# A change to a kernel

A Trainium2 kernel in raw Bass. Each change is traced through the code before it is run; then its result is given, and at the end why.

## The inputs

From the reference program:

~~~python
kernel_name = 'mk_adj_ffn_d1_adj_r2_63d396'
~~~

The reference program's inputs, by name, type and shape:

~~~text
x: float32 [8, 1024, 128]
adj: int32 [8, 1024, 1024]
L0_gnn_W: float32 [256, 128]
L0_gnn_b: float32 [128]
L0_ffn_route_id: int32 [64]
L0_ffn_Wi: float32 [256, 128]
L0_ffn_bi: float32 [256]
L0_ffn_Wr: float32 [2, 16, 256, 256]
L0_ffn_br: float32 [2, 16, 256]
L0_ffn_Ws: float32 [2, 1, 256, 256]
L0_ffn_bs: float32 [2, 1, 256]
L0_ffn_Wo: float32 [128, 256]
L0_ffn_bo: float32 [128]
~~~

## The kernel

This version passes the check below. Parts that the changes do not touch are left out, as marked.

~~~python
from contextlib import ExitStack
import concourse.bass as bass
from concourse import mybir
F32 = mybir.dt.float32
BF16 = mybir.dt.bfloat16
F16 = mybir.dt.float16
F32R = mybir.dt.float32r
I32 = mybir.dt.int32
U32 = mybir.dt.uint32
ALU = mybir.AluOpType
ACT = mybir.ActivationFunctionType
AX_X = mybir.AxisListType.X
P = 128
# ... lines 14 to 21 left out
SPLITS = 3
# ... lines 23 to 26 left out
HALF = 13
# ... lines 28 to 43 left out
TURN_OF = {p: q for q, p in enumerate(TURN_POS)}
# ... lines 45 to 55 left out
def gnn_ffn_program(nc, x, adj, gnn_W, gnn_b, route_id, Wi, bi, Wr, br, Ws, bs, Wo, bo, out):
    B, N, C = x.shape
    IT = N // P
    T = B * IT
    TT = IT - HUBS
    COLS = TT * P
    CW = COLS // CHUNKS
    HID = Wi.shape[0]
    HC = HID // P
    L, NE = Wr.shape[0], Wr.shape[1]
    E1 = NE + 1
    NB = L * NE + L + 1
    NG = len(CAPS)
    BANK = 512
    SMALL = 7 + 2 * SPLITS
    TABROW = N + P
    WROW = HC * HID
    NW = L * E1
    ROWS = NG * TT
# ... lines 75 to 81 left out
    assert NW == 34 and HC == 2 and L == 2 and WIDE[0] == TT and Q_LEFT == NT - 1
# ... lines 83 to 149 left out
    out_t = out.rearrange("b (t p) c -> b p t c", p=P)
    out_rows = out.rearrange("b (t p) c -> (b t) p c", p=P)
    tables = [nc.dram_tensor(f"feature_table{b}", [TABROW, C], F32, kind="Internal").ap() for b in range(B)]
    folded = nc.dram_tensor("folded_weights", [L * E1, P, WROW], F32, kind="Internal").ap()
    wr_t = Wr.rearrange("l e (j p) d -> (l e) p j d", p=P)
    ws_t = Ws.rearrange("l s (j p) d -> (l s) p j d", p=P)
    with ExitStack() as ctx:
        def sb(name, shape, dt=F32):
            return ctx.enter_context(nc.sbuf_tensor(name, shape, dt))
        def pb(name, shape, dt=F32):
            return ctx.enter_context(nc.psum_tensor(name, shape, dt))
# ... lines 161 to 165 left out
        before = sb("before", [P, P], BF16)
        onesb = sb("onesb", [P, P], BF16)
# ... lines 168 to 193 left out
        left_max = sb("left_max", [P, C])
        left_split = sb("left_split", [P, PARTS, C], F32R)
        gw = sb("gw", [P, 2, C])
        bias_rows = sb("bias_rows", [SPLITS, 2, 2, C], BF16)
        wiT = sb("wiT", [P, HID])
        woT = sb("woT", [P, HC, C])
        tile_bias = sb("tile_bias", [P, HC, L * T + 1])
        key = sb("key", [NB, L])
        route_row = sb("route_row", [1, T], BF16)
        route_f = sb("route_f", [1, 2, T])
        route = sb("route", [1, T], I32)
        route_in = sb("route_in", [1, T], I32)
        xs = sb("xs", [P, 4, IT, C])
        rstd = sb("rstd", [P, 2, T + 2 * IT])
        shift = sb("shift", [P, 2, T + 2 * IT])
# ... lines 209 to 214 left out
        xn = sb("xn", [P, IT, C])
        xsplit = sb("xsplit", [P, 2, PARTS, IT, C], F32R)
# ... lines 217 to 222 left out
        acc = sb("acc", [P, 8 * C])
# ... lines 224 to 229 left out
        zeros = sb("zeros", [P, C])
        floor = sb("floor", [P, 2, HUBS])
        gath = sb("gath", [P, TOPK, C])
        score = sb("score", [P, HUBS, N], F16)
        half_max = sb("half_max", [P, C])
        hub = sb("hub", [P, HUBS, C])
        hubT = sb("hubT", [P, HUBS, C])
        xnT = sb("xnT", [P, IT, C])
        h0 = sb("h0", [P, IT, C])
        h0T = xnT
        hT = sb("hT", [P, 2, HC, IT, P])
# ... lines 241 to 246 left out
        bias_raw, bias_rest, bias_last, bias_sum = (
            acc[0:SPLITS, i * 2 * C:(i + 1) * 2 * C].rearrange(
                "p (v c) -> p v c", v=2) for i in range(4))
        pick = aggT[0:NB, 0:L * T + 1]
        wsI = xs[:, 3, :, :].rearrange("p t c -> p (t c)").rearrange("p (l w) -> p l w", l=L)
        hT_flat = hT[:, :, :, :, :].rearrange("p a j t c -> p (a j t c)")
        NIN = 8
        NST = 8
        w_in = [hT_flat[:, i * HC * HID:(i + 1) * HC * HID].rearrange("p (j d) -> p j d", j=HC) for i in range(NIN)]
        wi_in = xnT[:, 0:HC, :]
        wo_in = xnT[:, HC:2 * HC, :].rearrange("p a c -> p (a c)")
        bias_in = xnT[0:NB, 2 * HC:3 * HC, :].rearrange("p a c -> p (a c)")
        slot_ps = [pb(f"slot_ps{i}", [P, 2 * BANK]) for i in range(2)]
        prep_ps = [pb(f"prep_ps{i}", [P, 1024], BF16) for i in range(2)]
        ffn_ps = [pb(f"ffn_ps{i}", [P, BANK]) for i in range(2)]
        ffn_b = [p[:, :].bitcast(BF16) for p in ffn_ps]
# ... lines 263 to 317 left out
        s_h0c = sem("s_h0c")
        s_in = sem("s_in")
        s_inr = sem("s_inr")
        s_l = [sem(f"s_l{l}") for l in range(L)]
        s_r = [sem(f"s_r{l}") for l in range(L)]
        s_w = [sem(f"s_w{i}") for i in range(IT)]
        s_o = sem("s_o")
        s_y = sem("s_y")
        s_out = [sem(f"s_out{i}") for i in range(2)]
# ... lines 327 to 349 left out
        r_w = [sem(f"r_w{l}") for l in range(L)]
# ... lines 351 to 364 left out
        r_l = [sem(f"r_l{l}") for l in range(L)]
        r_r = [sem(f"r_r{l}") for l in range(L)]
# ... lines 367 to 370 left out
        def at(table, p):
            return [i for i, place_ in enumerate(table) if place_ == p]
# ... lines 373 to 383 left out
        def ahead(s, p, many):
            n = (s - 1) * NT + TURN_OF[p] + many if p in TURN_OF else -1
# ... lines 386 to 388 left out
        def wait_ranks(eng, b, g):
            eng.wait_ge(s_q, 2 * IT * b + 2 * (g + 1))
            if b == 0:
                eng.wait_ge(s_qhalf, g + 1)
        def wait_folded_turn(eng, n):
            b, q = divmod(n, NT)
            if q == Q_LEFT:
                eng.wait_ge(s_agg, b + 1)
            else:
                eng.wait_ge(s_max, b * (NT - 1) + q + 1)
# ... lines 399 to 403 left out
        def bank_uses():
            masks = [(p, 0, "mask", i) for i, p in enumerate(MASK_PE)]
            weights = [(p, 1, "weight", m) for m, p in enumerate(WEIGHTS_AT)]
            return [u[2:] for u in sorted(masks + weights)]
        USES = bank_uses()
        def bank(use):
            return USES.index(use) % 2
        def wait_bank(eng, use):
            i = USES.index(use) - 2
            if i >= 0:
                kind, n = USES[i]
                if kind == "mask":
                    eng.wait_ge(s_turn[n % MASKS], 16 * (n // MASKS + 1))
                else:
                    eng.wait_ge(s_wfold, n + 1)
        def raw_weight(m):
            return ws_t[m] if m < L else wr_t[m - L]
        def turns(n):
# ... lines 422 to 428 stand in the diff
            eng.reg_mov(dma, 0)
# ... lines 430 to 435 stand in the diff
                        with eng.If(is_over > 0):
                            eng.reg_add(one, one, 1)
                            eng.reg_add(dma, dma, 16)
                            body(b * IT + HUBS + i, b, one, dma)
        @block.sync
        def _(sp):
            def load_x(b):
                if b == 3:
                    sp.wait_ge(s_wfold, NW)
                if b > 3:
                    sp.wait_ge(s_y, 2 * (b - 3))
                sp.dma_start(xs[:, b % 4, :, :], x_t[b]).then_inc(s_x[b % 2], 16)
            def load_adj(b, q):
                sp.dma_start(adj_sb[:, q % 4, :], adj_t[b * IT + ORDER[q]]).then_inc(s_adj[q % 4], 16)
# ... lines 450 to 457 left out
            sp.dma_start(bias_in[0:L * NE], br.rearrange("l e h -> (l e) h")).then_inc(s_small, 16)
            sp.dma_start(bias_in[L * NE:L * NE + L], bs.rearrange("l s h -> (l s) h")).then_inc(s_small, 16)
            sp.dma_start(bias_in[NB - 1:NB], bi.rearrange("(a n) -> a n", a=1)).then_inc(s_small, 16)
            sp.dma_start(gw[:, :, :], gnn_W.rearrange("(j p) d -> p j d", p=P)).then_inc(s_small, 16)
            for p in range(SPLITS):
                for which, vector in enumerate((gnn_b, bo)):
                    sp.dma_start(bias_raw[p:p + 1, which, :], vector.rearrange("(a n) -> a n", a=1)
                                 ).then_inc(s_small, 16)
            sp.dma_start(route_in[:, :], route_id.rearrange("(a n) -> a n", a=1)).then_inc(s_small, 16)
            for s, p in positions():
# ... lines 468 to 507 left out
                        sp.wait_ge(s_slot, (s - 2) * NT + Q_ORDERED + 1)
                    sp.dma_start_transpose(left_at[:, :, :], mask[:, left_place(s - 1), :]).then_inc(s_leftturn, 16)
                for m in weights_at(s, p, 1):
                    if m + NIN < NW:
                        sp.wait_ge(s_wT, m + 1)
                        sp.dma_start(w_in[m % NIN], raw_weight(m + NIN)).then_inc(s_wload[m % NIN], 16)
                if 0 <= k < B:
                    for i in at(LAYER_ACT[0], p - 1):
                        e = sp.value_load(route[0:1, k * IT + i:k * IT + i + 1], min_val=0, max_val=NE)
                        sp.wait_ge(s_r[0], k * IT + i + 1)
                        sp.dma_start(wst[:, i, :], folded[bass.ds(e + E1, 1)].rearrange("a p w -> (a p) w")
                                     ).then_inc(s_w[i], 16)
                    if k + 1 < B:
                        for i in at(LAYER_ACT[1], p - 1):
# ... lines 522 to 532 stand in the diff
                e = sp.value_load(route[0:1, bass.ds(t, 1)], min_val=0, max_val=NE)
                for l in range(L):
                    sp.dma_start(wst[:, l, :], folded[bass.ds(e + l * E1, 1)].rearrange("a p w -> (a p) w")
                                 ).then_inc(r_w[l], 16)
                sp.wait_ge(s_const, CONSTS)
                sp.wait_ge(r_y, one)
# ... lines 539 to 545 stand in the diff
            pool.memset(onesb[:, :], 1.0).then_inc(s_memset, 1)
            pool.wait_ge(s_memset, 2)
            pool.affine_select(out=ident[:, :], in_=ident[:, :], compare_op=ALU.not_equal, fill=1.0,
                               base=0, pattern=[[-1, P]], channel_multiplier=1).then_inc(s_memset, 1)
            pool.affine_select(out=before[:, :], in_=onesb[:, :], compare_op=ALU.is_gt, fill=0.0,
                               base=0, pattern=[[1, P]], channel_multiplier=-1).then_inc(s_memset, 1)
            pool.affine_select(out=earlier[:, :], in_=onesb[:, :], compare_op=ALU.is_gt, fill=0.0,
                               base=0, pattern=[[1, P]], channel_multiplier=-1).then_inc(s_const, 1)
            pool.memset(of_tile[:, :], 0.0).then_inc(s_memset, 1)
            pool.memset(edge[:, 0:1], 0.0).then_inc(s_places, 1)
            pool.memset(edge[:, 1:2], -float(NONE)).then_inc(s_places, 1)
            pool.wait_ge(s_memset, 5)
            for g in range(NG):
                pool.affine_select(out=of_tile[:, :], in_=of_tile[:, :], compare_op=ALU.not_equal, fill=1.0,
# ... lines 560 to 595 left out
            def gather(b, j):
                part, signal = (0, s_gathA) if j < HALF else (1, s_gathB)
# ... lines 598 to 601 left out
                if j == HALF * part and b > 0:
                    pool.wait_ge(s_redA if part == 0 else s_hub, b)
# ... lines 604 to 644 left out
            for s, p in positions():
                n = ahead(s, p, POOL_AHEAD)
                if n is not None and n % NT in POOL_HOT:
# ... lines 648 to 664 left out
            def tile_again(t, b, one, dma):
# ... lines 666 to 671 left out
            again(pool, tile_again)
        @block.scalar
        def _(act):
# ... lines 675 to 677 left out
            def normalise(to, source, t):
                return act.activation(to, source, ACT.Identity, bias=shift[:, 0, t], scale=rstd[:, 0, t])
            def finish(k, p):
                if p == XT_ACT:
                    act.wait_ge(s_leftmax, k + 1)
                    for g in range(2):
                        act.wait_ge(s_nT, 3 * k + g + 1)
                        act.activation(xnT[:, 4 * g:4 * g + 4, :].rearrange("p t c -> p (t c)"),
                                       ffn_ps[1 - g][:, :], ACT.Copy).then_inc(s_nTc, 1)
                if p == HUBT_ACT:
                    act.wait_ge(s_nT, 3 * k + 3)
                    act.activation(hubT[:, :, :].rearrange("p t c -> p (t c)"), ffn_ps[1][:, 0:HUBS * C],
                                   ACT.Copy).then_inc(s_nTc, 1)
                for g in at(H0_AT, p):
                    if k > 0:
                        act.wait_ge(s_out[g], 16 * k)
                    act.wait_ge(s_norm, k + 3)
                    act.wait_ge(s_leftidx, k + 1)
                    for i in range(4 * g, 4 * g + (4 if k < B - 1 else 2)):
                        t = (k + 2) * IT + i
                        ins = act.activation(h0[:, i, :], xs[:, k % 4, i, :], ACT.Identity, bias=shift[:, 1, t:t + 1],
                                             scale=rstd[:, 1, t:t + 1])
                    ins.then_inc(s_h0, 1)
                for g in at(TURN_ACT, p):
                    act.wait_ge(s_h0T, 2 * k + g + 1)
                    act.activation(h0T[:, 4 * g:4 * g + 4, :].rearrange("p t c -> p (t c)"),
                                   ffn_ps[1 - g][:, :], ACT.Copy).then_inc(s_h0c, 1)
                for i in at(W_ACT, p):
# ... lines 706 to 712 stand in the diff
                        for j in range(HC):
                            ins = act.activation(hT[:, 1 - l, j, i, :], ffn_ps[(i + 1) % 2][:, j * P:(j + 1) * P],
                                                 ACT.Relu, bias=tile_bias[:, j, l * T + k * IT + i:l * T + k * IT + i + 1])
                        ins.then_inc(s_r[l], 1)
            def prepare(s, p):
                for jt in at(RANK_ACT[s > 0], p):
                    for c in range(CHUNKS if s > 0 else 1):
                        act.wait_ge(s_rank, 2 * IT * s + 2 * jt + c + 1)
                        if jt == 0 and c == 0 and s >= 2:
                            act.wait_ge(s_agg, s - 1)
                            act.wait_ge(s_totals, 16 * (s - 1))
                        act.activation(rank[:, s % 2, jt, c * CW:(c + 1) * CW], prep_f[c][:, 0:CW],
                                       ACT.Copy, bias=float(NONE)).then_inc(s_q, 1 if s > 0 else 2)
                for n in at(XN_AT[s > 0], p):
# ... lines 727 to 731 left out
                    for i in range(2 * n, 2 * n + 2):
                        t = s * IT + i
                        ins = normalise(xn[:, i, :], xs[:, s % 4, i, :], slice(t, t + 1))
# ... lines 735 to 742 left out
            def distance(n):
# ... lines 744 to 751 left out
                act.activation(away[:, i % AWAYS, 0:wide * P], rank[:, b % 2, g, 0:wide * P],
                               ACT.Square, bias=ranks[:, r - 1:r], scale=-1.0).then_inc(s_away, 1)
            def one_hot(n):
# ... lines 755 to 759 left out
                if r == 1:
                    wait_ranks(act, b, g)
                    act.activation(onehot[:, unit(n), 0:wide * P], rank[:, b % 2, g, 0:wide * P],
                                   ACT.Relu, bias=ranks[:, 1:2], scale=-1.0).then_inc(s_acthot, 1)
                else:
                    i = b * len(SQUARED) + SQUARED.index(q)
                    act.wait_ge(s_away, i + 1)
                    act.activation(onehot[:, unit(n), 0:wide * P], away[:, i % AWAYS, 0:wide * P],
                                   ACT.Relu, bias=1.0, scale=-1.0).then_inc(s_acthot, 1)
# ... lines 769 to 778 left out
            for s, p in positions():
# ... lines 780 to 806 left out
                if n is not None and n % NT in ACT_HOT:
                    one_hot(n)
                n = ahead(s, p, ACT_AHEAD + 1)
                if n is not None and n % NT in SQUARED:
                    distance(n)
            def tile_again(t, b, one, dma):
# ... lines 813 to 815 left out
                normalise(xn[:, 0, :], xs[:, 0, 0, :], one_tile).then_inc(r_xn, 1)
                act.wait_ge(s_const, CONSTS)
                act.wait_ge(r_T, one)
                act.activation(xnT[:, 0, :], ffn_ps[0][:, 0:C], ACT.Copy)
                act.activation(hubT[:, 0, :], ffn_ps[1][:, 0:C], ACT.Copy).then_inc(r_Tc, 1)
# ... lines 821 to 825 left out
                act.activation(h0T[:, 0, :], ffn_ps[1][:, 0:C], ACT.Copy).then_inc(r_h0c, 1)
                act.wait_ge(s_const, CONSTS)
                act.wait_ge(r_in, one)
                for j in range(HC):
                    ins = act.activation(hT[:, 0, j, 0, :], slot_ps[0][:, j * P:(j + 1) * P], ACT.Relu,
                                         bias=tile_bias[:, j, L * T:L * T + 1])
                ins.then_inc(r_inr, 1)
                for l in range(L):
                    act.wait_ge(s_const, CONSTS)
                    act.wait_ge(r_l[l], one)
                    for j in range(HC):
                        ins = act.activation(hT[:, 1 - l, j, 0, :], ffn_ps[l][:, j * P:(j + 1) * P], ACT.Relu,
                                             bias=tile_bias[:, j, bass.ds(t + l * T, 1)])
                    ins.then_inc(r_r[l], 1)
            again(act, tile_again)
        @block.tensor
# ... lines 842 to 848 stand in the diff
                if q == Q_ORDERED:
                    pe.wait_ge(s_leftturn, 16 * (b + 1))
                    if n >= 2:
                        wait_folded_turn(pe, n - 2)
                    for jt in range(NG):
                        mm = pe.matmul(slot_ps[n % 2][:, jt * P:(jt + 1) * P], left_at[:, jt, :], raised[:, :],
                                       start=True, stop=True)
                    mm.then_inc(s_slot, 1)
                    return
                wide = WIDE[q]
                if q == 0:
                    pe.wait_ge(s_split, b + 1)
                if q == Q_LEFT:
                    pe.wait_ge(s_leftlo, b + 1)
                if q in ACT_HOT:
                    pe.wait_ge(s_acthot, b * len(ACT_HOT) + ACT_HOT.index(q) + 1)
                elif q in POOL_HOT:
# ... lines 866 to 870 left out
                for part in range(PARTS):
                    rows = left_split[:, part, :] if q == Q_LEFT else xsplit[:, b % 2, part, TURNS[q][0], :]
                    for c0 in range(0, wide * P, BANK):
                        c1 = min(c0 + BANK, wide * P)
                        mm = pe.matmul(slot_ps[n % 2][:, c0:c1], rows, onehot[:, unit(n), c0:c1],
                                       start=(part == 0), stop=(part == PARTS - 1))
                mm.then_inc(s_slot, 1)
            def left(b, p):
                small = prep_f[0][:, FREE0:BANK]
                if p == SUM_TOTALS_AT:
                    pe.wait_ge(s_counts, b + 1)
                    for i in range(2):
                        mm = pe.matmul(small[:, i * TT:(i + 1) * TT], counts[:, i, :], of_tile[:, :], start=True,
                                       stop=True)
                    mm.then_inc(s_summed, 1)
                if p == NUMBER_AT:
                    pe.wait_ge(s_flag, b + 1)
                    pe.matmul(small[:, 2 * TT:3 * TT], earlier[:, :], flag[:, :], start=True, stop=False)
                    for t in range(1, TT):
                        mm = pe.matmul(small[:, 2 * TT + t:3 * TT], onesb[:, :], flag[:, 0:TT - t], start=False,
                                       stop=(t == TT - 1))
                    mm.then_inc(s_number, 1)
                if p == FIND_AT:
                    pe.wait_ge(s_listed, b + 1)
                    for t in range(TT):
                        mm = pe.matmul(small[:, 3 * TT:3 * TT + 2 + NG], listed[:, t, :], places[:, :, t],
                                       start=(t == 0), stop=(t == TT - 1))
                    mm.then_inc(s_found, 1)
            def finish(k, p):
                if p == XT_PE:
# ... lines 901 to 903 left out
                    for g in range(2):
                        if k > 0:
                            pe.wait_ge(s_y, 2 * k - 1 + g)
                        for i in range(4):
                            for part in range(PARTS):
                                mm = pe.matmul(ffn_ps[1 - g][:, i * P:(i + 1) * P], xsplit[:, k % 2, part, 4 * g + i, :],
                                               identr[:, :], start=(part == 0), stop=(part == PARTS - 1))
                        mm.then_inc(s_nT, 1)
                if p == HUBT_PE:
                    pe.wait_ge(s_nTc, 3 * k + 1)
                    pe.wait_ge(s_hub, HUBS * (k + 1))
                    for h in range(HUBS):
                        mm = pe.transpose(ffn_ps[1][:, h * P:(h + 1) * P], hub[:, h, :], ident[:, :])
                    mm.then_inc(s_nT, 1)
                for n in at(GNN_AT, p):
                    g, first = n // 2, 2 * n
# ... lines 920 to 922 left out
                    if n % 2 == 0:
                        start_with_bias(ffn_ps[g][:, :], 0)
                    for i in (first, first + 1):
                        o = ffn_ps[g][:, (i % 4) * P:(i % 4 + 1) * P]
                        a = hubT[:, i, :] if i < HUBS else aggT[:, (i - HUBS) * P:(i - HUBS + 1) * P]
                        pe.matmul(o, xnT[:, i, :], gw[:, 0, :], start=False, stop=False)
                        mm = pe.matmul(o, a, gw[:, 1, :], start=False, stop=(i % 4 == 3))
                    if n % 2 == 1:
                        mm.then_inc(s_gnn, 1)
                for g in at(TURN_PE, p):
                    pe.wait_ge(s_h0, 2 * k + g + 1)
                    if k == B - 1:
                        pe.wait_ge(s_h0half, g + 1)
                    for i in range(4):
                        mm = pe.transpose(ffn_ps[1 - g][:, i * P:(i + 1) * P], h0[:, 4 * g + i, :], ident[:, :])
# ... lines 938 to 948 stand in the diff
                    for i in at(LAYER_PE[l], p):
                        pe.wait_ge(s_w[i], (k * L + l + 1) * 16)
# ... lines 951 to 959 stand in the diff
                                mm = pe.matmul(ffn_ps[(i + 1) % 2][:, j * P:(j + 1) * P], wst[:, i, c0:c0 + P],
                                               hT[:, l, kc, i, :], start=(kc == 0), stop=(kc == HC - 1))
# ... lines 962 to 974 stand in the diff
                        if jt == 0:
                            for i, many in enumerate(turns((s + 1) * TT)):
                                pe.wait_ge(s_turn[i], 16 * many)
                            if s > 0:
                                pe.wait_ge(s_q, 2 * IT * s - 1 + c)
                            if s == 1 and c == 1:
                                pe.wait_ge(s_qhalf, IT)
                        elif s == 0:
                            pe.wait_ge(s_qhalf if c else s_q, jt if c else 2 * jt)
                        else:
                            pe.wait_ge(s_q, 2 * IT * s + 2 * jt + c - 1)
                        cols = slice(c * CW, (c + 1) * CW)
                        mm = pe.matmul(prep_f[c][:, 0:CW], before[:, :], adjT[:, jt, cols],
                                       start=True, stop=True)
                        mm.then_inc(s_rank, 1)
            def set_up():
                pe.wait_ge(s_small, SMALL * 16)
                for j in range(HC):
                    pe.transpose(slot_ps[0][:, j * P:(j + 1) * P], wi_in[:, j, :], ident[:, :])
                for j in range(HC):
                    pe.transpose(slot_ps[0][:, (HC + j) * P:(HC + j + 1) * P], wo_in[:, j * P:(j + 1) * P], ident[:, :])
                pe.wait_ge(s_places, len(CAP_RUNS) + 2)
                mm = pe.matmul(slot_ps[1][0:ROWS, BANK:BANK + 1], places[0:1, 2:2 + NG, :].rearrange("p g t -> p (g t)"),
                               onesb[0:1, 0:1], start=True, stop=True)
                mm.then_inc(s_setup, 1)
            for s, p in positions():
                if (s, p) == (0, ROUTE_AT):
                    pe.wait_ge(s_route, 1)
                    pe.matmul(slot_ps[1][0:NB, 0:T], onesb[0:1, 0:NB], route_row[:, :], start=True, stop=True
                              ).then_inc(s_routed, 1)
                if (s, p) == (0, PICK_AT):
                    pe.wait_ge(s_pick, 1)
                    for j in range(HC):
                        mm = pe.matmul(slot_ps[1][:, (L * T + 1) * j:(L * T + 1) * (j + 1)],
                                       bias_in[:, j * P:(j + 1) * P], pick, start=True, stop=True)
                    mm.then_inc(s_picked, 1)
# ... lines 1011 to 1020 left out
                if s == 0:
                    for i in at(MASK_PE, p):
                        pe.wait_ge(s_mask, i + 1)
                        wait_bank(pe, ("mask", i))
                        for jt in range(NG):
                            mm = pe.transpose(ffn_b[bank(("mask", i))][:, jt * P:(jt + 1) * P],
                                              mask[:, i % MASKS, jt * P:(jt + 1) * P], identb[:, :])
                        mm.then_inc(s_turnps, 1)
                if s < B:
                    prepare(s, p)
                if (s, p) == (B + 1, VERDICT_AT):
                    pe.wait_ge(s_above, 1)
                    pe.matmul(prep_f[0][0:1, 0:B * TT], onesb[:, 0:1],
                              verdict[:, :, :].rearrange("p b t -> p (b t)"), start=True,
                              stop=True).then_inc(s_overs, 1)
                for m in weights_at(s, p, 0):
# ... lines 1037 to 1041 left out
                    for kc in range(HC):
                        for hc in range(HC):
                            mm = pe.transpose(ffn_ps[bank(("weight", m))][:, (kc * HC + hc) * P:(kc * HC + hc + 1) * P],
                                              w_in[m % NIN][:, hc, kc * P:(kc + 1) * P], ident[:, :])
                    mm.then_inc(s_wT, 1)
            def tile_again(t, b, one, dma):
                pe.wait_ge(s_const, CONSTS)
                pe.wait_ge(r_xn, one)
                pe.transpose(ffn_ps[0][:, 0:P], xn[:, 0, :], ident[:, :])
                pe.wait_ge(s_const, CONSTS)
                pe.wait_ge(r_hub, one)
                pe.transpose(ffn_ps[1][:, 0:P], hub[:, 0, :], ident[:, :]).then_inc(r_T, 1)
                pe.wait_ge(s_const, CONSTS)
                pe.wait_ge(r_Tc, one)
                start_with_bias(ffn_ps[0][:, :], 0)
                pe.matmul(ffn_ps[0][:, 0:C], xnT[:, 0, :], gw[:, 0, :], start=False, stop=False)
                pe.matmul(ffn_ps[0][:, 0:C], hubT[:, 0, :], gw[:, 1, :], start=False, stop=True).then_inc(r_gnn, 1)
                pe.wait_ge(s_const, CONSTS)
                pe.wait_ge(r_h0, one)
                pe.transpose(ffn_ps[1][:, 0:P], h0[:, 0, :], ident[:, :]).then_inc(r_h0T, 1)
                pe.wait_ge(s_const, CONSTS)
                pe.wait_ge(r_h0c, one)
                for j in range(HC):
                    mm = pe.matmul(slot_ps[0][:, j * P:(j + 1) * P], wiT[:, j * P:(j + 1) * P], h0T[:, 0, :],
                                   start=True, stop=True)
                mm.then_inc(r_in, 1)
                for l in range(L):
# ... lines 1069 to 1071 left out
                    for j in range(HC):
                        for kc in range(HC):
                            c0 = kc * HID + j * P
                            mm = pe.matmul(ffn_ps[l][:, j * P:(j + 1) * P], wst[:, l, c0:c0 + P],
                                           hT[:, l, kc, 0, :], start=(kc == 0), stop=(kc == HC - 1))
                    mm.then_inc(r_l[l], 1)
                pe.wait_ge(s_const, CONSTS)
                pe.wait_ge(r_r[L - 1], one)
                start_with_bias(slot_ps[1][:, 0:BANK], 1)
                for kc in range(HC):
                    mm = pe.matmul(slot_ps[1][:, 0:C], hT[:, 0, kc, 0, :], woT[:, kc, :], start=False,
                                   stop=(kc == HC - 1))
                mm.then_inc(r_o, 1)
            again(pe, tile_again)
        @block.vector
        def _(dve):
# ... lines 1088 to 1090 left out
            def newton_rstd(out_r, v, sd, r, e):
# ... lines 1092 to 1094 left out
                step(dve.scalar_tensor_tensor(out=out_r, in0=e, scalar=1.5, in1=r, op0=ALU.add, op1=ALU.mult))
# ... lines 1096 to 1104 left out
            def fold(b, q):
# ... lines 1106 to 1110 left out
                if q == 0:
                    dve.tensor_scalar(acc[:, 0:cols], slot_ps[n % 2][:, 0:cols], 0.0, None, ALU.max).then_inc(s_max, 1)
                elif q < Q_LEFT:
                    dve.wait_ge(s_max, b * (NT - 1) + q)
                    dve.tensor_tensor(acc[:, 0:cols], slot_ps[n % 2][:, 0:cols], acc[:, 0:cols], ALU.max
                                      ).then_inc(s_max, 1)
                else:
# ... lines 1118 to 1120 left out
                    dve.tensor_tensor(aggT[:, :], slot_ps[n % 2][:, 0:cols], acc[:, 0:cols], ALU.max
                                      ).then_inc(s_agg, 1)
            def keep_left(b):
# ... lines 1124 to 1127 left out
                for jt in range(NG):
                    part = left_score[:, jt * P:(jt + 1) * P]
                    ins = dve.scalar_tensor_tensor(out=part, in0=slot_ps[n % 2][:, jt * P:(jt + 1) * P],
# ... lines 1131 to 1135 left out
                step(dve.scalar_tensor_tensor(out=left_spread[:, :], in0=left_top[:, :], scalar=0.0,
                                              in1=lane[:, 0:1].to_broadcast([P, 8]), op0=ALU.is_equal, op1=ALU.mult))
                dve.scalar_tensor_tensor(out=left_idx[:, :], in0=left_spread[:, :], scalar=base[:, 0:1],
                                         in1=left_top[:, :], op0=ALU.add, op1=ALU.subtract).then_inc(s_leftidx, 1)
            def left(b, p):
                small = prep_f[0][:, FREE0:BANK]
# ... lines 1142 to 1144 left out
                if p == LIST_AT:
# ... lines 1146 to 1148 left out
                    step(dve.scalar_tensor_tensor(out=place, in0=flag[:, :], scalar=-float(UNLISTED),
                                                  in1=small[:, 2 * TT:3 * TT], op0=ALU.mult, op1=ALU.add))
                    ins = dve.tensor_tensor(listed, number[:, :].unsqueeze(1).to_broadcast([P, TT, P]),
                                            place.unsqueeze(2).to_broadcast([P, TT, P]), ALU.is_equal)
                    ins.then_inc(s_listed, 1)
                if p == FOUND_AT:
# ... lines 1155 to 1157 left out
                    dve.tensor_scalar(least[:, :], small[:, 3 * TT + 2:3 * TT + 2 + NG], float(ABOVE), None, ALU.add)
                    step(dve.tensor_reduce(node[:, :], small[:, 3 * TT:3 * TT + 2], AX_X, ALU.add))
                    dve.tensor_scalar(own_row[:, :], node[:, :], 0.0, lane[:, 0:1], ALU.is_equal, ALU.mult)
                    step(dve.tensor_scalar(node_from[:, :], node[:, :], -1.0, float(N), ALU.mult, ALU.add))
                    dve.scalar_tensor_tensor(out=node_row[:, :], in0=node[:, :], scalar=float(b * N),
                                             in1=own_row[:, :], op0=ALU.add, op1=ALU.add).then_inc(s_noderow, 1)
# ... lines 1164 to 1168 left out
            def count(b):
                dve.wait_ge(s_totals, 16 * (b + 1))
                step(dve.scalar_tensor_tensor(out=empty[:, :], in0=totals[:, :], scalar=NONE - 0.5,
                                              in1=edge[:, 1:2].to_broadcast([ROWS, P]), op0=ALU.is_ge, op1=ALU.mult))
                step(dve.tensor_tensor(counts[:, 1, :], empty[:, :], totals[:, :], ALU.add))
                dve.scalar_tensor_tensor(out=counts[:, 0, :], in0=counts[:, 1, :], scalar=caps[:, 0:1],
                                         in1=edge[:, 0:1].to_broadcast([ROWS, P]), op0=ALU.subtract, op1=ALU.max
                                         ).then_inc(s_counts, 1)
            def statistics(b, i):
                dve.bn_stats(stats[:, 0, i, :], xs[:, b % 4, i, :])
            def norm_pair(s, p):
                which = norms(s)
                own = slice(s * IT, (s + 1) * IT)
                if p == NORM_AT[s > 0]:
                    dve.drain()
                    halves = [stats[:, which, :, 1:3], stats[:, which, :, 4:6]]
                    dve.tensor_tensor(mv[:, which, :, :], halves[0], halves[1], ALU.add)
                    step(dve.tensor_tensor(apart[:, which, :], halves[0][:, :, :, 0], halves[1][:, :, :, 0],
                                           ALU.subtract))
                    step(dve.scalar_tensor_tensor(out=apart[:, which, :], in0=apart[:, which, :], scalar=C / 4.0,
                                                  in1=apart[:, which, :], op0=ALU.mult, op1=ALU.mult))
                    step(dve.tensor_tensor(mv[:, which, :, 1], mv[:, which, :, 1], apart[:, which, :], ALU.add))
                    dve.tensor_scalar(mv[:, which, :, 1], mv[:, which, :, 1], 1.0 / C, EPS, ALU.mult, ALU.add
                                      ).then_inc(s_var, 1)
                if p == NEWTON_AT[s > 0]:
                    dve.wait_ge(s_std, s + 1)
                    newton_rstd(rstd[:, which, own], mv[:, which, :, 1], std[:, which, :], inverse[:, which, :],
                                newton[:, which, :])
                    dve.scalar_tensor_tensor(out=shift[:, which, own], in0=mv[:, which, :, 0], scalar=-0.5,
                                             in1=rstd[:, which, own], op0=ALU.mult, op1=ALU.mult
# ... lines 1199 to 1227 left out
            def rows_to_gather(s):
# ... lines 1229 to 1232 left out
                dve.scalar_tensor_tensor(out=spread[:, :], in0=top[:, h, 0:TOPK], scalar=0.0,
                                         in1=lane[:, 0:1].to_broadcast([P, TOPK]), op0=ALU.is_equal, op1=ALU.mult)
# ... lines 1235 to 1237 left out
                dve.scalar_tensor_tensor(out=idx[:, s % 2, h, :], in0=spread[:, :], scalar=base[:, 0:1],
                                         in1=top[:, h, 0:TOPK], op0=ALU.add, op1=ALU.subtract
# ... lines 1240 to 1244 left out
            def reduce_half(b, h, part, piece):
                n = b * HUBS + h + 1
                if part == 0 and piece == 0:
# ... lines 1248 to 1250 left out
                elif part == 0:
# ... lines 1252 to 1256 left out
                elif piece == 0:
# ... lines 1258 to 1269 left out
            def split_biases():
                part = [bias_rows[:, :, p, :] for p in range(2)]
                row = [ident[0:SPLITS, p:p + 1] for p in range(SPLITS)]
                dve.wait_ge(s_small, SMALL * 16)
                step(dve.tensor_copy(part[0], bias_raw))
                step(dve.tensor_tensor(bias_rest, bias_raw, part[0], ALU.subtract))
                step(dve.tensor_copy(part[1], bias_rest))
                step(dve.tensor_tensor(bias_last, bias_rest, part[1], ALU.subtract))
                step(dve.tensor_scalar(bias_sum, part[0], row[0], None, ALU.mult))
                step(dve.scalar_tensor_tensor(out=bias_sum, in0=part[1], scalar=row[1], in1=bias_sum, op0=ALU.mult,
                                              op1=ALU.add))
                step(dve.scalar_tensor_tensor(out=bias_sum, in0=bias_last, scalar=row[2], in1=bias_sum,
                                              op0=ALU.mult, op1=ALU.add))
                dve.tensor_copy(bias_rows[:, :, 0, :], bias_sum).then_inc(s_bias, 1)
                dve.drain()
            def first_setup():
                dve.wait_ge(s_setup, 1)
                dve.tensor_copy(wiT[:, :], slot_ps[0][:, 0:HID])
                dve.tensor_copy(woT[:, :, :].rearrange("p j n -> p (j n)"), slot_ps[0][:, HID:HID + HC * C])
                dve.tensor_scalar(caps[:, :], slot_ps[1][0:ROWS, BANK:BANK + 1], float(NONE), None, ALU.add)
            def vectors():
# ... lines 1291 to 1296 left out
                for l in range(L):
                    dve.tensor_scalar(key[:, l:l + 1], lane[0:NB, :], -(l + 1.0) * NE - 0.5, None, ALU.add)
# ... lines 1299 to 1302 left out
                dve.tensor_scalar(route[:, :], rf, float(NE), None, ALU.add).then_inc(s_route, 1)
            def pick_rows():
                dve.wait_ge(s_routed, 1)
                for l in range(L):
                    row = L * NE + l
                    dve.tensor_scalar(pick[:, l * T:(l + 1) * T], slot_ps[1][0:NB, 0:T], key[:, l:l + 1],
                                      ident[0:NB, row:row + 1], ALU.is_equal, ALU.add)
                dve.tensor_copy(pick[:, L * T:L * T + 1], ident[0:NB, NB - 1:NB]).then_inc(s_pick, 1)
            def fold_weights(m):
# ... lines 1312 to 1314 left out
                o = wst[:, m % NST, 0:HC * HID]
                if m < L:
                    step(dve.tensor_copy(wsI[:, m, :], ffn_ps[bank(("weight", m))][:, :]))
                    for j in range(HC):
                        c0 = j * HID + j * P
                        dve.tensor_tensor(wsI[:, m, c0:c0 + P], wsI[:, m, c0:c0 + P], ident[:, :], ALU.add)
                    dve.drain()
                    dve.tensor_copy(o, wsI[:, m, :]).then_inc(s_wfold, 1)
                else:
                    dve.tensor_tensor(o, ffn_ps[bank(("weight", m))][:, :], wsI[:, (m - L) // NE, :], ALU.add
                                      ).then_inc(s_wfold, 1)
            def finish(k, p):
                for g in at(SUM_AT, p):
                    dve.wait_ge(s_gnn, 2 * k + g + 1)
                    dve.scalar_tensor_tensor(out=xs[:, k % 4, 4 * g:4 * g + 4, :].rearrange("p t c -> p (t c)"),
                                             in0=ffn_ps[g][:, :], scalar=0.0,
                                             in1=xs[:, k % 4, 4 * g:4 * g + 4, :].rearrange("p t c -> p (t c)"),
                                             op0=ALU.max, op1=ALU.add).then_inc(s_sum, 1)
                for g in at(SUM_STATS_AT, p):
                    dve.wait_ge(s_sum, 2 * k + g + 1)
                    for i in range(4 * g, 4 * g + 4):
                        dve.bn_stats(stats[:, 1, i, :], xs[:, k % 4, i, :])
                for g in at(H0_AT, p) if k == B - 1 else []:
                    dve.wait_ge(s_out[g], 16 * k)
                    dve.wait_ge(s_norm, k + 3)
                    for i in (4 * g + 2, 4 * g + 3):
                        t = (k + 2) * IT + i
                        ins = dve.tensor_scalar(h0[:, i, :], xs[:, k % 4, i, :], rstd[:, 1, t:t + 1], shift[:, 1, t:t + 1],
# ... lines 1343 to 1352 stand in the diff
                              for i in range(2))
                dve.drain()
                dve.tensor_scalar(many, over_count, LISTED + 0.5, None, ALU.is_gt)
                step(dve.tensor_scalar(late, over_count, 0.5, None, ALU.is_gt))
                dve.scalar_tensor_tensor(out=many, in0=degree, scalar=TOPK + 0.5, in1=many, op0=ALU.is_gt,
                                         op1=ALU.add)
                step(dve.scalar_tensor_tensor(out=late, in0=numbered, scalar=P - 0.5, in1=late, op0=ALU.is_gt,
                                              op1=ALU.mult))
                dve.tensor_tensor(verdict[:, :, :], many, late, ALU.add).then_inc(s_above, 1)
            dve.wait_ge(s_x[0], 16)
            for i in range(IT):
                statistics(0, i)
            for s, p in positions():
                if 1 <= s <= B and p in TURN_OF:
# ... lines 1367 to 1371 left out
                if n is not None and n % NT in DVE_HOT:
# ... lines 1373 to 1379 left out
                if s == 0:
                    for jt in at(RANK_DVE, p):
                        dve.wait_ge(s_rank, 2 * jt + 2)
                        dve.tensor_scalar(rank[:, 0, jt, CW:2 * CW], prep_f[1][:, 0:CW], float(NONE), None, ALU.add
                                          ).then_inc(s_qhalf, 1)
                    for i in at(MASK_COPY, p):
                        dve.wait_ge(s_turnps, i + 1)
                        dve.tensor_copy(adjT[:, :, i * P:(i + 1) * P],
                                        ffn_b[bank(("mask", i))][:, :].rearrange("p (j c) -> p j c", c=P)
# ... lines 1389 to 1398 left out
                if (s, p) == (0, PICK_AT):
                    dve.wait_ge(s_picked, 1)
                    dve.tensor_copy(tile_bias[:, :, :].rearrange("p j n -> p (j n)"),
                                    slot_ps[1][:, 0:HC * (L * T + 1)]).then_inc(s_biases, 1)
# ... lines 1403 to 1416 left out
            def tile_again(t, b, one, dma):
# ... lines 1418 to 1427 left out
                step(dve.tensor_scalar(idx[:, 0, 0, :], top[:, 0, 0:TOPK], -1.0, base[:, 0:1],
                                       ALU.mult, ALU.add).then_inc(r_idx, 1))
# ... lines 1430 to 1436 left out
                step(dve.scalar_tensor_tensor(out=xs[:, 1, 0, :], in0=ffn_ps[0][:, 0:C], scalar=0.0,
                                              in1=xs[:, 0, 0, :], op0=ALU.max, op1=ALU.add))
                step(dve.bn_stats(stats[:, 1, 0, :], xs[:, 1, 0, :]))
                step(dve.bn_aggr(mv[:, 1, 0, :], stats[:, 1, 0, :]))
                step(dve.tensor_scalar(mv[:, 1, 0, 1:2], mv[:, 1, 0, 1:2], EPS, None, ALU.add).then_inc(r_var, 1))
# ... lines 1442 to 1445 left out
                step(dve.tensor_scalar(h0[:, 0, :], xs[:, 1, 0, :], mv[:, 1, 0, 0:1], rstd[:, 1, 0:1], ALU.subtract,
# ... lines 1447 to 1449 left out
                step(dve.tensor_tensor(y[:, 0, :], slot_ps[1][:, 0:C], xs[:, 1, 0, :], ALU.add).then_inc(r_y, 1))
            again(dve, tile_again)
# ... lines 1452 to 1454 left out
def kernel(**inputs):
# ... lines 1456 to 1461 left out
    for name in _INS:
        a = _np.ascontiguousarray(inputs[name])
        arrays[f"in_{name}_dram"] = a
        args.append(nc.dram_tensor(f"in_{name}_dram", a.shape, _mybir.dt.from_np(a.dtype), kind="ExternalInput").ap())
    for i, (shape, dtype) in enumerate(_OUTS):
        dt = _mybir.dt.from_np(_np.dtype(dtype))
        args.append(nc.dram_tensor(f"out_{i}_dram", shape, dt, kind="ExternalOutput").ap())
    gnn_ffn_program(nc, *args)
    r = _run(nc, [arrays], core_ids=[0])
    got = tuple(r.results[0][f"out_{i}_dram"] for i in range(len(_OUTS)))
    return got[0]
~~~

## The check

Each version is built for the chip and then run in the instruction-level simulator with its race detector on. The run must end, and the outputs must be finite and agree with the reference within bounds. A version can fail by a data race, a semaphore race, a deadlock, NaN or inf, wrong values, a read of memory that it has not written, or a refusal by the build. The simulator fills memory that was never written with NaN and refuses most reads of bytes that still belong to an earlier tile.

## Change 1, to the kernel above

~~~diff
--- before.py
+++ after.py
@@ -422,7 +422,13 @@
             return [len(range(i, n, MASKS)) for i in range(MASKS)]
         def matrix(m):
             return (m, NE) if m < L else ((m - L) // NE, (m - L) % NE)
-        def again(eng, body):
+        def wide_out(k, g, j):
+            return slot_ps[g][:, j * BANK:(j + 1) * BANK] if k == B - 1 else ffn_ps[1 - j][:, :]
+        def out_parts(k, g):
+            if (k, g) == (B - 1, 1):
+                return [(ffn_ps[0][:, 0:2 * P], 4, 2), (slot_ps[0][:, 0:2 * P], 6, 2)]
+            return [(ffn_ps[1 - g][:, :], 4 * g, 4)]
+        def again(eng, body, before_any=None):
             one = eng.alloc_register(f"again_{eng.engine.name}")
             dma = eng.alloc_register(f"again16_{eng.engine.name}")
             eng.reg_mov(one, 0)
@@ -430,6 +436,8 @@
             eng.wait_ge(s_over, 1)
             some_over = eng.value_load(over_any[0:1, 0:1], min_val=0, max_val=1)
             with eng.If(some_over > 0):
+                if before_any is not None:
+                    before_any()
                 for b in range(B):
                     with eng.Fori(0, TT) as i:
                         is_over = eng.value_load(over[0:1, bass.ds(b * TT + i, 1)], min_val=0, max_val=1)
@@ -522,11 +530,12 @@
                             sp.wait_ge(s_r[1], k * IT + i + 1)
                             load_expert(k + 1, i)
                     for g in at(Y_AT, p):
-                        sp.wait_ge(s_y, 2 * k + g + 1)
-                        sp.dma_start(out_t[k, :, 4 * g:4 * g + 4, :], y[:, 4 * g:4 * g + 4, :]
-                                     ).then_inc(s_out[g], 16)
-            for g in range(2):
-                sp.wait_ge(s_out[g], 16 * B)
+                        for part, (o, i, many) in enumerate(out_parts(k, g)):
+                            sp.wait_ge(s_y, 2 * k + g + 1 + part)
+                            sp.dma_start(out_t[k, :, i:i + many, :], y[:, i:i + many, :]).then_inc(s_out[g], 16)
+            def all_stored():
+                sp.wait_ge(s_out[0], 16 * B)
+                sp.wait_ge(s_out[1], 16 * (B + 1))
             def tile_again(t, b, one, dma):
                 sp.dma_start(adj_sb[:, 0, :], adj_t[bass.ds(t, 1)].rearrange("a p n -> (a p) n")).then_inc(r_adj, 16)
                 sp.dma_start(xs[:, 0, 0, :], x_rows[bass.ds(t, 1)].rearrange("a p c -> (a p) c")).then_inc(r_x, 16)
@@ -539,7 +548,8 @@
                 sp.dma_start(out_rows[bass.ds(t, 1)].rearrange("a p c -> (a p) c"), y[:, 0, :]).then_inc(r_stored, 16)
                 sp.wait_ge(s_const, CONSTS)
                 sp.wait_ge(r_stored, dma)
-            again(sp, tile_again)
+            again(sp, tile_again, before_any=all_stored)
+            all_stored()
         @block.gpsimd
         def _(pool):
             pool.memset(ident[:, :], 0.0).then_inc(s_memset, 1)
@@ -706,7 +716,7 @@
                     g, j = divmod(i, 2)
                     act.wait_ge(s_in, 4 * k + 2 * g + j + 1)
                     act.activation(hT[:, 0, j, 4 * g:4 * g + 4, :].rearrange("p t c -> p (t c)"),
-                                   ffn_ps[1 - j][:, :], ACT.Relu, bias=tile_bias[:, j, L * T:L * T + 1]).then_inc(s_inr, 1)
+                                   wide_out(k, g, j), ACT.Relu, bias=tile_bias[:, j, L * T:L * T + 1]).then_inc(s_inr, 1)
                 for l in range(L):
                     for i in at(LAYER_ACT[l], p):
                         act.wait_ge(s_l[l], k * IT + i + 1)
@@ -842,7 +852,7 @@
         def _(pe):
             pe.wait_ge(s_const, CONSTS)
             def start_with_bias(bank, which):
-                pe.matmul(bank, onesb[0:SPLITS, :], bias_rows[:, which, 0:1, :].to_broadcast([SPLITS, BANK // C, C]),
+                pe.matmul(bank, onesb[0:SPLITS, :], bias_rows[:, which, 0:1, :].to_broadcast([SPLITS, bank.shape[1] // C, C]),
                           start=True, stop=False)
             def turn(b, q):
                 n = b * NT + q
@@ -938,11 +948,13 @@
                     mm.then_inc(s_h0T, 1)
                 for i in at(W_PE, p):
                     g, j = divmod(i, 2)
-                    if g == 0:
+                    if k == B - 1:
+                        pe.wait_ge(s_h0c, 2 * k + g + 1)
+                    elif g == 0:
                         pe.wait_ge(s_h0c, 2 * k + j + 1)
                     else:
                         pe.wait_ge(s_inr, 4 * k + j + 1)
-                    pe.matmul(ffn_ps[1 - j][:, :], wiT[:, j * P:(j + 1) * P],
+                    pe.matmul(wide_out(k, g, j), wiT[:, j * P:(j + 1) * P],
                               h0T[:, 4 * g:4 * g + 4, :].rearrange("p t c -> p (t c)"),
                               start=True, stop=True).then_inc(s_in, 1)
                 for l in range(L):
@@ -951,9 +963,11 @@
                         if i >= 2:
                             pe.wait_ge(s_r[l], k * IT + i - 1)
                         elif l == 0:
-                            pe.wait_ge(s_inr, 4 * k + 3 + i)
+                            pe.wait_ge(s_inr, 4 * k + (3 + i if k < B - 1 else 2))
                         else:
                             pe.wait_ge(s_r[0], k * IT + 7 + i)
+                        if (k, l, i) == (B - 1, 0, 4):
+                            pe.wait_ge(s_inr, 4 * k + 4)
                         for j in range(HC):
                             for kc in range(HC):
                                 c0 = kc * HID + j * P
@@ -962,13 +976,13 @@
                         mm.then_inc(s_l[l], 1)
                 for g in at(OUT_AT, p):
                     pe.wait_ge(s_r[1], k * IT + 7 + g)
-                    start_with_bias(ffn_ps[1 - g][:, :], 1)
-                    for i in range(4 * g, 4 * g + 4):
-                        o = ffn_ps[1 - g][:, (i % 4) * P:(i % 4 + 1) * P]
-                        for kc in range(HC):
-                            mm = pe.matmul(o, hT[:, 0, kc, i, :], woT[:, kc, :], start=False,
-                                           stop=(i % 4 == 3 and kc == HC - 1))
-                    mm.then_inc(s_o, 1)
+                    for o, first, many in out_parts(k, g):
+                        start_with_bias(o, 1)
+                        for i in range(many):
+                            for kc in range(HC):
+                                mm = pe.matmul(o[:, i * P:(i + 1) * P], hT[:, 0, kc, first + i, :], woT[:, kc, :],
+                                               start=False, stop=(i == many - 1 and kc == HC - 1))
+                        mm.then_inc(s_o, 1)
             def prepare(s, p):
                 for jt in at(RANK_PE[s > 0], p):
                     for c in range(CHUNKS):
@@ -1343,10 +1357,11 @@
                                                 ALU.mult, ALU.add)
                     ins.then_inc(s_h0half, 1)
                 for g in at(Y_AT, p):
-                    dve.wait_ge(s_o, 2 * k + g + 1)
-                    dve.tensor_tensor(y[:, 4 * g:4 * g + 4, :].rearrange("p t c -> p (t c)"), ffn_ps[1 - g][:, :],
-                                      xs[:, k % 4, 4 * g:4 * g + 4, :].rearrange("p t c -> p (t c)"),
-                                      ALU.add).then_inc(s_y, 1)
+                    for part, (o, i, many) in enumerate(out_parts(k, g)):
+                        dve.wait_ge(s_o, 2 * k + g + 1 + part)
+                        dve.tensor_tensor(y[:, i:i + many, :].rearrange("p t c -> p (t c)"), o,
+                                          xs[:, k % 4, i:i + many, :].rearrange("p t c -> p (t c)"),
+                                          ALU.add).then_inc(s_y, 1)
             def judge():
                 over_count, degree, numbered = (record[:, :, i * TT:(i + 1) * TT] for i in range(3))
                 many, late = (score[:, 0, i * B * TT:(i + 1) * B * TT].rearrange("p (b t) -> p b t", t=TT)
~~~

### Trace

1. The diff, hunk by hunk.
 - Helpers: `wide_out` picks `slot_ps[g]` bank j when k == B-1, else `ffn_ps[1 - j]`. `out_parts` splits (B-1, 1) into `ffn_ps[0][:, 0:256]` (tiles 4, 5) and `slot_ps[0][:, 0:256]` (tiles 6, 7).
 - `again` gets `before_any`, called inside the `If`.
 - Sync: stores run per part. The final waits become `all_stored`, with `s_out[1]` at 16*(B+1), placed inside the `If` and after `again`.
 - Scalar: the W step reads `wide_out`.
 - Tensor: the bias broadcast count follows `bank.shape[1]`; W waits on `s_h0c` alone at k = B-1; layer 0 waits change on `s_inr`; the output loop runs over `out_parts`.
 - Vector: the residual add runs per part on `s_o`, `s_y`.

2. Are `slot_ps` banks free when W of k = B-1 writes them? Turns and folds run under `1 <= s <= B` with b = s-1; finish works on k = s-2, so k = B-1 is at s = B+1, after all turns in program order on each engine. The last DVE reads of `slot_ps` still have to be complete. W's wait is `s_h0c` 2k+g+1, raised by ACT after `s_h0T`, which PE raises after `s_h0`, which ACT raises after `s_norm` k+3 and `s_leftidx` k+1. The `s_norm` value B+2 comes from `norm_pair` for s = B+1, which opens with `dve.drain()`, later on DVE than the folds. `keep_left` ends at `s_leftidx`, and the final fold also raises `s_agg` B. The chain closes the reads. The verdict matmul uses `prep_f`, not `slot_ps`.

3. W data. `h0T[:, 4g:4g+4]` is written by ACT and signalled by `s_h0c` 2k+g+1, exactly the new wait. For i = 0, 1 it is 2k+1; for i = 2, 3 it is 2k+2. The four destinations are slot 0 bank 0, slot 0 bank 1, slot 1 bank 0, slot 1 bank 1: 512 fp32 each, one full 2 KiB bank. No bank is reused among them, so dropping the `s_inr` wait for g = 1 costs no protection. The Trainium skill on PSUM limits one matmul output to one bank; `slot_ps` is [P, 1024], so each slice fits. ACT waits `s_in` 4k+i+1 and reads the same slice that PE wrote.

4. W's overwrite of `hT[:, 0]` by ACT: earlier readers are PE output matmuls of k-1. They precede W on PE, matmuls complete in program order by the skill's tensor page, and ACT's `s_in` wait follows them.

5. Layer 0, i = 0 and 1, at k = B-1 now waits `s_inr` 4k+2, formerly 4k+3+i. Data needed: `hT[:, 0, kc, 0..1]`, from g = 0 with both j, signalled at 4k+2. Banks needed: i = 0 writes `ffn_ps[1]`, i = 1 writes `ffn_ps[0]`.

6. Question: who last read those banks? TURN_ACT reads `ffn_ps[1]` (g = 0) and `ffn_ps[0]` (g = 1), raising `s_h0c` 2k+1 and 2k+2. PE must have waited for 2k+2 before layer i = 1. W i = 2 does that. Does it come first on PE? The position tables are untouched, and the old layer i = 0 waited `s_inr` 4k+3, which depends on W i = 2's `s_in`; with a single in-order PE stream it must precede, or the passing version would hang. So 2k+2 has been seen before layer 0, i = 0. Both banks are free.

7. Layer 0, later trips. i = 2 and 3 read tiles 2, 3 (g = 0), with `s_r[0]` k*IT+1 and +2 freeing the banks. i = 4 reads tiles from g = 1: the added `s_inr` 4k+4 covers both j. i = 5 to 7 follow on PE. Could that wait hang? ACT's W i = 3 needs `s_in` 4k+4, whose W on PE precedes layer i = 1 (the old wait there was 4k+4). ACT's W i = 3 likewise had to precede ACT's layer i = 1. PE's i = 4 comes after `s_r` for i = 2, so no cycle forms.

8. Layer 1 keeps `s_r[0]` k*IT+7+i. Its i = 0 writes `ffn_ps[1]`, last read for tile 6 (value 7); i = 1 writes `ffn_ps[0]`, tile 7 (value 8). These are unaffected.

9. Output g = 0: `ffn_ps[1]`, wait `s_r[1]` k*IT+7, covering tile 6 in that bank. g = 1: wait k*IT+8, covering tile 7 in `ffn_ps[0]`, plus `hT` tiles 4 to 7. The second part goes to slot 0 bank 0, last read by ACT for W i = 0 (`s_inr` 4k+1, seen by PE as 4k+2). Each part's bias matmul has start=True over 256 columns, with `[SPLITS, 2, C]` as moving operand: shapes 256 = 2*128. `start` clears written-bits of the whole bank, but nothing else in either bank is still accumulating. All four tile matmuls per part land on columns the bias wrote. The other bias calls pass 512 columns and keep a count of 4.

10. Does DVE reading part 0 collide with PE on part 1? The banks differ: `ffn_ps[0]` against slot 0 bank 0, so no collision of the kind the skill describes.

11. Counts. `s_o` before k = B-1: 2B-2. It then goes 2B-1, 2B, 2B+1. DVE waits 2k+g+1+part: 2B-1, 2B, 2B+1. `s_y` follows the same values and SP's waits match. Printed users of `s_y` (`load_x`, XT_PE) stop at smaller values. A middle trip such as k = 1, g = 1 has one part and value 4, as before.

12. `s_out[1]` gets 16*B + 16 in total, and only the sum 16*(B+1) is waited for. The two last stores may be in flight together on that semaphore; the skill warns that an intermediate threshold could be met by a mixture, but the full total needs every engine of both. The earlier waits `16 * k` reach 16*(B-1) and precede the last stores through h0, `s_y`.

13. `y` slices 4:6 and 6:8 are disjoint, so DVE's second add does not touch bytes the first store reads. Where `y` is declared is left out; the extents equal the old 4:8.

14. Moved final wait. SP now waits `s_over` and loads `over_any` before the stores are confirmed. If a tile is redone, `before_any` runs before the DMAs that overwrite `xs[:, 0, 0, :]` and `adj_sb`, and before the repeated store to `out_rows`. If none is, `all_stored` runs afterwards. Both paths wait for every store. Other engines pass the default None, as they never had this wait.

15. `tile_again` reuse of slot 0: PE writes it after `r_h0c`, downstream of DVE's own tile work, which follows DVE's residual reads. ACT's reads of `slot_ps` precede its own `r_h0c`.

16. Weighing. The riskiest access is layer 0 writing `ffn_ps[0]` after the weaker 4k+2 wait; `pe.wait_ge(s_h0c, 2 * k + g + 1)` for W i = 2 closes it. Second is the first W write to `slot_ps`, closed by the same `s_h0c` chain. No fault was found; residual doubt lies in left-out position tables and fold lines. The forecast is that the version passes.

Verdict before the run: it passes the check (chance of passing: 89 in 100).

### Result

The version passed the check.

## Why change 1 passed

A near version was refused by the build:

~~~text
AssertionError: matmul output free dimension mismatch: expected 512 (rhs free dimension), but got 256
  line 851, in gnn_ffn_program: @block.tensor
  line 1032, in _: finish(s - 2, p)
  line 980, in finish: start_with_bias(o, 1)
  line 855, in start_with_bias: pe.matmul(bank, onesb[0:SPLITS, :], bias_rows[:, which, 0:1, :].to_broadcast([SPLITS, BANK // C, C]),
~~~

From that version to this one:

~~~diff
--- before.py
+++ after.py
@@ -853,5 +853,5 @@
             pe.wait_ge(s_const, CONSTS)
             def start_with_bias(bank, which):
-                pe.matmul(bank, onesb[0:SPLITS, :], bias_rows[:, which, 0:1, :].to_broadcast([SPLITS, BANK // C, C]),
+                pe.matmul(bank, onesb[0:SPLITS, :], bias_rows[:, which, 0:1, :].to_broadcast([SPLITS, bank.shape[1] // C, C]),
                           start=True, stop=False)
             def turn(b, q):
~~~

The place that breaks most easily is the bias matmul opening each output group. `out_parts(B - 1, 1)` gives two destinations, `ffn_ps[0][:, 0:2 * P]` and `slot_ps[0][:, 0:2 * P]`, each 256 columns, where every earlier group had 512. The moving operand must have as many columns as the destination.

`to_broadcast([SPLITS, bank.shape[1] // C, C])` gives 2 rows of 128 = 256 for each part, and 4 rows = 512 for the full-bank calls. The near version kept `BANK // C`, always 4 rows. Its build stopped in `start_with_bias(o, 1)` with "expected 512 (rhs free dimension), but got 256". That equality is a builder rule, taken from the message; the refusal happens before any program exists.

The retimed waits also hold by the printed code. Layer 0 reads its first tiles after `s_inr` 4k+2, tile 4 after the added 4k+4, and `ffn_ps[0]` is free because W's `s_h0c` 2k+2 wait precedes it on the tensor queue. `all_stored` stands before any redone tile and again after `again`. How the chip behaves here is not run.

The trace in hindsight. The forecast was right. Step 9 decided it: it matched `[SPLITS, 2, C]` to 256 columns and kept 4 rows for the full-bank calls. Step 6 inferred order from the old waits because the position tables are left out. Step 2 leaned on an `s_norm` increment that is not printed, and step 13 on the left-out declaration of `y`. The pass settles those doubts for the simulator only.

To carry over. When a helper that filled a whole PSUM bank is given a narrower slice, check that every operand width inside it follows the slice rather than a bank constant, and that its remaining full-width callers still match.
